# A change to a kernel

A Trainium2 kernel in raw Bass. Each change is traced through the code before it is run; then its result is given, and at the end why.

## The kernel

This version passes the check below.

~~~python
from contextlib import ExitStack
import concourse.bass as bass
from concourse import mybir
F32 = mybir.dt.float32
F32R = mybir.dt.float32r
I32 = mybir.dt.int32
U32 = mybir.dt.uint32
ALU = mybir.AluOpType
ACT = mybir.ActivationFunctionType
def bass_dlrm_tower(nc, ids, dense, tables, small_ids, small_tables, w1_pairs, w1_dense, w2, params, out):
    P = 128
    B, D = dense.shape
    NT = len(tables)
    NL = len(small_tables)
    F = NT + NL + 1
    TILES = B // P
    SLOT = 32
    NS = P // SLOT
    NQ = P // NS
    HALF = (F - 1) // 2
    KP = w1_pairs.shape[0]
    NKP = w1_pairs.shape[1]
    H1 = w1_pairs.shape[2]
    H2 = w2.shape[2]
    J1, J2 = H1 // P, H2 // P
    GF = 4
    groups = [list(range(a, min(a + GF, NT))) for a in range(0, NT, GF)]
    NG = len(groups)
    QC = 8
    NCH = NQ // QC
    QB = 4
    KR = 125
    LK = [tbl.shape[0] // KR for tbl in small_tables]
    LKMAX = max(LK)
    RAW, OH = 3, 8
    assert all(k * KR == tbl.shape[0] for k, tbl in zip(LK, small_tables))
    def onehots_before(i):
        return sum(LK[:i])
    with ExitStack() as ctx:
        def sb(name, shape, dt=F32):
            return ctx.enter_context(nc.sbuf_tensor(name, shape, dt))
        def psum(name, shape):
            return ctx.enter_context(nc.psum_tensor(name, shape, F32))
        def sem(name):
            return ctx.enter_context(nc.semaphore(name))
        ids_sb = sb("ids_sb", [P, TILES, NT], I32)
        x_sb = sb("x_sb", [P, TILES, D])
        rows = sb("rows", [P, 2, NT, D])
        small_ids_sb = sb("small_ids_sb", [P, RAW, B], I32)
        table_sb = sb("table_sb", [P, RAW, LKMAX, D])
        table_hi = sb("table_hi", [P, 2, LKMAX, D], F32R)
        table_lo = sb("table_lo", [P, 2, LKMAX, D], F32R)
        onehot = sb("onehot", [P, OH, B], F32R)
        row_no_i = sb("row_no_i", [P, len(set(LK)), LKMAX], I32)
        row_no = sb("row_no", [P, len(set(LK)), LKMAX])
        ident = sb("ident", [P, P])
        featT = sb("featT", [P, TILES, NQ, NS, SLOT])
        xT = sb("xT", [P, TILES, P])
        gram = sb("gram", [P, 2, NQ, F])
        gramT = sb("gramT", [P, 2, F + HALF, SLOT])
        pairs = sb("pairs", [P, 2, F, HALF])
        pairsT = sb("pairsT", [P, 2, NKP, P])
        w1p_sb = sb("w1p_sb", [P, NKP, H1])
        w1d_sb = sb("w1d_sb", [P, 2, H1])
        w1x = sb("w1x", [P, H1])
        w2_sb = sb("w2_sb", [P, J1, H2])
        par_sb = sb("par_sb", [P, J1 + J2 + J2])
        h1T = sb("h1T", [P, 2, J1, P])
        h2T = sb("h2T", [P, 2, J2, P])
        y_sb = sb("y_sb", [1, P, TILES])
        tr_ps = psum("tr_ps", [P, 2, GF, P])
        gram_ps = psum("gram_ps", [P, 2, 2, 512])
        mlp_ps = psum("mlp_ps", [P, 2, 512])
        ids_in, x_in, w1p_in, w1d_in, w2_in, par_in = map(sem, (
            "ids_in", "x_in", "w1p_in", "w1d_in", "w2_in", "par_in"))
        rows_in = [[sem(f"rows_in_{t}_{g}") for g in range(NG)] for t in range(TILES)]
        ident_zero, ident_ready, pad_zero = sem("ident_zero"), sem("ident_ready"), sem("pad_zero")
        w1x_ready = sem("w1x_ready")
        table_in = [sem(f"table_in_{i}") for i in range(NL)]
        small_ids_in = [sem(f"small_ids_in_{i}") for i in range(NL)]
        iota_done, row_no_ready = sem("iota_done"), sem("row_no_ready")
        hi_ready, lo_ready, onehot_made = sem("hi_ready"), sem("lo_ready"), sem("onehot_made")
        onehot_used, lookup_stored = sem("onehot_used"), sem("lookup_stored")
        tr_done = sem("tr_done")
        dense_slot, tr_stored = sem("dense_slot"), sem("tr_stored")
        gram_done = sem("gram_done")
        diag_act, diag_dve = sem("diag_act"), sem("diag_dve")
        gramT_ready, pairs_ready = sem("gramT_ready"), sem("pairs_ready")
        pairsT_done, pairsT_ready = sem("pairsT_done"), sem("pairsT_ready")
        h1_done, h1_ready = sem("h1_done"), sem("h1_ready")
        h2_done, h2_ready = sem("h2_done"), sem("h2_ready")
        y_done, y_ready, y_out = sem("y_done"), sem("y_ready"), sem("y_out")
        LAST = TILES - 1
        def h1_block(t, j):
            if t == LAST:
                return (tr_ps[:, 0, 0, :], tr_ps[:, 1, 0, :], gram_ps[:, 0, 0, 0:P], gram_ps[:, 0, 1, 0:P])[j]
            return mlp_ps[:, j % 2, (j // 2) * P:(j // 2 + 1) * P]
        def turn(t, g):
            return 1 + t * NG + g
        block = ctx.enter_context(nc.Block())
        @block.sync
        def _(sp):
            def small_table(i):
                if i >= RAW:
                    sp.wait_ge(onehot_made, onehots_before(i - RAW + 1))
                src = small_tables[i].rearrange("(p k) d -> p k d", p=KR)
                for part in (slice(0, KR // 16 * 16), slice(KR // 16 * 16, KR)):
                    sp.dma_start(table_sb[part, i % RAW, 0:LK[i], :], src[part]).then_inc(table_in[i], 16)
                every = bass.AP(small_ids.tensor, small_ids[i:i + 1, :].offset, [[0, P], [1, B]])
                sp.dma_start(small_ids_sb[:, i % RAW, :], every).then_inc(small_ids_in[i], 16)
            sp.dma_start(ids_sb[:, :, :], ids.rearrange("(p t) f -> p t f", t=TILES)).then_inc(ids_in, 16)
            small_table(0)
            sp.dma_start(x_sb[:, :, :], dense.rearrange("(p t) d -> p t d", t=TILES)).then_inc(x_in, 16)
            for i in range(1, NL):
                small_table(i)
            sp.dma_start(par_sb[:, :], params).then_inc(par_in, 16)
            sp.dma_start(w1d_sb[:, :, :], w1_dense).then_inc(w1d_in, 16)
            sp.dma_start(w1p_sb[0:KP, :, :], w1_pairs).then_inc(w1p_in, 16)
            sp.dma_start(w2_sb[:, :, :], w2).then_inc(w2_in, 16)
            sp.wait_ge(y_ready, TILES)
            sp.dma_start(out.rearrange("(a p t) o -> a p (t o)", a=1, t=TILES), y_sb[:, :, :]).then_inc(y_out, 16)
            sp.wait_ge(y_out, 16)
        @block.gpsimd
        def _(pool):
            nc.gpsimd.memset(ident[:, :], 0.0).then_inc(ident_zero, 1)
            pool.wait_ge(ident_zero, 1)
            nc.gpsimd.affine_select(out=ident[:, :], in_=ident[:, :], compare_op=ALU.not_equal, fill=1.0,
                                    base=0, pattern=[[-1, P]], channel_multiplier=1).then_inc(ident_ready, 1)
            for m, n in enumerate(sorted(set(LK))):
                last = nc.gpsimd.iota(row_no_i[:, m, :], pattern=[[1, LKMAX]], base=0, channel_multiplier=n)
            last.then_inc(iota_done, 1)
            pool.wait_ge(ids_in, 16)
            for t in range(TILES):
                for g, fs in enumerate(groups):
                    if t >= 2:
                        pool.wait_ge(tr_done, turn(t - 2, g) + 1)
                    for f in fs:
                        pool.indirect_dma_start(
                            out=rows[:, t % 2, f, :], out_offset=None, in_=tables[f][:, :],
                            in_offset=bass.IndirectOffsetOnAxis(ap=ids_sb[:, t, f:f + 1].bitcast(U32), axis=0),
                        ).then_inc(rows_in[t][g], 16)
        def store_features(copy, t, g, n):
            fs = groups[g]
            src = tr_ps[:, n % 2, 0:len(fs), :].rearrange("d f (s q) -> d f s q", s=NS)
            dst = featT[:, t, :, :, 1 + fs[0]:2 + fs[-1]].rearrange("d q s f -> d f s q")
            return copy(dst, src)
        def store_diagonal(copy, t, c, s):
            src = gram_ps[SLOT * s:SLOT * (s + 1), (t * NCH + c) % 2, :, 0:QB * NS * F]
            src = src.rearrange("p b (q r g) -> p b q r g", q=QB, r=NS)[:, :, :, s, :]
            dst = gram[SLOT * s:SLOT * (s + 1), t % 2, c * QC:(c + 1) * QC, :]
            return copy(dst.rearrange("p (b q) g -> p b q g", q=QB), src)
        @block.scalar
        def _(act):
            def features(t, g):
                n = turn(t, g)
                act.wait_ge(tr_done, n + 1)
                store_features(nc.scalar.copy, t, g, n).then_inc(tr_stored, 1)
            def diagonals(t, c):
                act.wait_ge(gram_done, t * NCH + c + 1)
                if c == 0 and t >= 2:
                    act.wait_ge(gramT_ready, t - 1)
                for s in (0, 1):
                    last = store_diagonal(nc.scalar.copy, t, c, s)
                last.then_inc(diag_act, 1)
            def hidden1(t):
                if t >= 2:
                    act.wait_ge(h2_done, J2 * (t - 1))
                for j in range(J1):
                    act.wait_ge(h1_done, t * J1 + j + 1)
                    nc.scalar.activation(h1T[:, t % 2, j, :], h1_block(t, j), ACT.Relu,
                                         bias=par_sb[:, j:j + 1]).then_inc(h1_ready, 1)
            def hidden2(t):
                if t >= 2:
                    act.wait_ge(y_done, t - 1)
                for j in range(J2):
                    act.wait_ge(h2_done, t * J2 + j + 1)
                    nc.scalar.activation(h2T[:, t % 2, j, :], mlp_ps[:, j, 0:P], ACT.Relu,
                                         bias=par_sb[:, J1 + j:J1 + j + 1]).then_inc(h2_ready, 1)
            def result(t):
                act.wait_ge(y_done, t + 1)
                nc.scalar.copy(y_sb[0:1, :, t], mlp_ps[0:1, 0, 0:P]).then_inc(y_ready, 1)
            def high_part(i):
                act.wait_ge(table_in[i], 32)
                if i >= 2:
                    act.wait_ge(onehot_used, onehots_before(i - 1))
                nc.scalar.copy(table_hi[0:KR, i % 2, 0:LK[i], :],
                               table_sb[0:KR, i % RAW, 0:LK[i], :]).then_inc(hi_ready, 1)
            def store_lookup(i):
                act.wait_ge(onehot_used, onehots_before(i + 1))
                dst = featT[:, :, :, :, 1 + NT + i].rearrange("d t q s -> d t s q")
                src = gram_ps[:, i % 2, 0, :].rearrange("d (t s q) -> d t s q", t=TILES, s=NS)
                nc.scalar.copy(dst, src).then_inc(lookup_stored, 1)
            high_part(0)
            act.wait_ge(tr_done, 1)
            act.wait_ge(dense_slot, 1)
            nc.scalar.copy(xT[:, :, :], tr_ps[:, 0, :, :]).then_inc(tr_stored, 1)
            for i in range(NL):
                if i + 1 < NL:
                    high_part(i + 1)
                store_lookup(i)
                features(i // NG, i % NG)
            for g in range(NG):
                if turn(0, g) > NL:
                    features(0, g)
            act.wait_ge(par_in, 16)
            for t in range(TILES):
                for c in range(NCH):
                    diagonals(t, c)
                    if t >= 1:
                        if c == 1:
                            hidden1(t - 1)
                        if c == 2:
                            hidden2(t - 1)
                        if c == 3:
                            result(t - 1)
                if t + 1 < TILES:
                    for g in range(NG):
                        if turn(t + 1, g) > NL:
                            features(t + 1, g)
            hidden1(LAST)
            hidden2(LAST)
            result(LAST)
        @block.vector
        def _(dve):
            def diagonals(t, c):
                dve.wait_ge(gram_done, t * NCH + c + 1)
                for s in (2, 3):
                    last = store_diagonal(nc.vector.tensor_copy, t, c, s)
                last.then_inc(diag_dve, 1)
            def arrange_pairs(t):
                dve.wait_ge(diag_dve, NCH * (t + 1))
                dve.wait_ge(diag_act, NCH * (t + 1))
                src = gram[:, t % 2, :, :].rearrange("p q g -> p g q")
                nc.vector.transpose(gramT[:, t % 2, 0:F, :], src)
                nc.vector.transpose(gramT[:, t % 2, F:F + HALF, :], src[:, 0:HALF, :]).then_inc(gramT_ready, 1)
                dve.wait_ge(gramT_ready, t + 1)
                if t >= 2:
                    dve.wait_ge(pairsT_done, t - 1)
                flat = gramT[:, t % 2, :, :].rearrange("p g f -> p (g f)")
                diag = bass.AP(flat.tensor, flat.offset + SLOT, [list(flat.ap[0]), [SLOT + 1, F], [SLOT, HALF]])
                nc.vector.tensor_copy(pairs[:, t % 2, :, :], diag).then_inc(pairs_ready, 1)
            def pairs_turned(t):
                dve.wait_ge(pairsT_done, t + 1)
                if t >= 2:
                    dve.wait_ge(h1_done, J1 * (t - 1))
                nc.vector.tensor_copy(pairsT[0:KP, t % 2, :, :],
                                      mlp_ps[0:KP, 1, 0:NKP * P].rearrange("p (c b) -> p c b", c=NKP)
                                      ).then_inc(pairsT_ready, 1)
            def low_part(i):
                dve.wait_ge(hi_ready, i + 1)
                if i >= 2:
                    dve.wait_ge(onehot_used, onehots_before(i - 1))
                nc.vector.tensor_tensor(table_lo[0:KR, i % 2, 0:LK[i], :], table_sb[0:KR, i % RAW, 0:LK[i], :],
                                        table_hi[0:KR, i % 2, 0:LK[i], :].bitcast(F32),
                                        ALU.subtract).then_inc(lo_ready, 1)
            def onehots(i):
                dve.wait_ge(small_ids_in[i], 16)
                kind = sorted(set(LK)).index(LK[i])
                for k in range(LK[i]):
                    n = onehots_before(i) + k
                    if n >= OH:
                        dve.wait_ge(onehot_used, n - OH + 1)
                    nc.vector.tensor_scalar(onehot[0:KR, n % OH, :], small_ids_sb[0:KR, i % RAW, :],
                                            row_no[0:KR, kind, k:k + 1], None,
                                            ALU.is_equal).then_inc(onehot_made, 1)
            nc.vector.memset(featT[:, :, :, :, F:SLOT], 0.0).then_inc(pad_zero, 1)
            dve.wait_ge(iota_done, 1)
            nc.vector.tensor_copy(row_no[:, :, :], row_no_i[:, :, :]).then_inc(row_no_ready, 1)
            dve.wait_ge(row_no_ready, 1)
            dve.wait_ge(tr_done, 1)
            nc.vector.tensor_copy(featT[:, :, :, :, 0].rearrange("d t q s -> d t s q"),
                                  tr_ps[:, 0, :, :].rearrange("d t (s q) -> d t s q", s=NS)).then_inc(dense_slot, 1)
            for i in range(NL):
                low_part(i)
                onehots(i)
            dve.wait_ge(w1d_in, 16)
            nc.vector.tensor_tensor(w1x[:, :], w1d_sb[:, 0, :], w1d_sb[:, 1, :], ALU.add).then_inc(w1x_ready, 1)
            for t in range(TILES):
                for c in range(NCH):
                    diagonals(t, c)
                    if t >= 1 and c == 0:
                        pairs_turned(t - 1)
                arrange_pairs(t)
            pairs_turned(LAST)
        @block.tensor
        def _(pe):
            def turn_features(t, g):
                n = turn(t, g)
                pe.wait_ge(rows_in[t][g], 16 * len(groups[g]))
                if n >= 2:
                    pe.wait_ge(tr_stored, n - 1)
                for i, f in enumerate(groups[g]):
                    last = nc.tensor.transpose(tr_ps[:, n % 2, i, :], rows[:, t % 2, f, :], ident[:, :])
                last.then_inc(tr_done, 1)
            def gram_chunk(t, c):
                m = t * NCH + c
                if m >= 2:
                    pe.wait_ge(diag_act, m - 1)
                    pe.wait_ge(diag_dve, m - 1)
                for i in range(QC):
                    q = c * QC + i
                    four = featT[:, t, q, :, :]
                    dst = gram_ps[:, m % 2, i // QB, (i % QB) * NS * F:(i % QB + 1) * NS * F]
                    last = nc.tensor.matmul(dst.rearrange("p (s f) -> p s f", s=NS),
                                            four.rearrange("d s f -> d (s f)"), four[:, :, 0:F],
                                            start=True, stop=True)
                last.then_inc(gram_done, 1)
            def turn_pairs(t):
                pe.wait_ge(pairs_ready, t + 1)
                if t >= 1:
                    pe.wait_ge(h2_ready, J2 * t)
                flat = pairs[:, t % 2, :, :].rearrange("p f k -> p (f k)")
                for c in range(NKP):
                    last = nc.tensor.transpose(mlp_ps[0:KP, 1, c * P:(c + 1) * P], flat[:, c * KP:(c + 1) * KP],
                                               ident[:, :])
                last.then_inc(pairsT_done, 1)
            def layer1_dense(t, j):
                nc.tensor.matmul(h1_block(t, j), w1x[:, j * P:(j + 1) * P], xT[:, t, :], start=True, stop=False)
            def layer1(t):
                pe.wait_ge(pairsT_ready, t + 1)
                if 1 <= t < LAST:
                    pe.wait_ge(y_ready, t)
                for j in range(J1):
                    if t < LAST:
                        if j >= 2:
                            pe.wait_ge(h1_ready, t * J1 + j - 1)
                        layer1_dense(t, j)
                    for c in range(NKP):
                        last = nc.tensor.matmul(h1_block(t, j), w1p_sb[0:KP, c, j * P:(j + 1) * P],
                                                pairsT[0:KP, t % 2, c, :], start=False, stop=(c == NKP - 1))
                    last.then_inc(h1_done, 1)
            def layer2_product(t, j, c):
                last = nc.tensor.matmul(mlp_ps[:, j, 0:P], w2_sb[:, c, j * P:(j + 1) * P],
                                        h1T[:, t % 2, c, :], start=(c == 0), stop=(c == J1 - 1))
                if c == J1 - 1:
                    last.then_inc(h2_done, 1)
            def layer2(t):
                for j in range(J2):
                    pe.wait_ge(h1_ready, t * J1 + J1 - 1 + j)
                    for c in range(J1):
                        if j == 0 and c == J1 - 1:
                            pe.wait_ge(h1_ready, (t + 1) * J1)
                        layer2_product(t, j, c)
            def layer2_last(t):
                pe.wait_ge(y_ready, t)
                for c in range(J1):
                    pe.wait_ge(h1_ready, t * J1 + c + 1)
                    for j in range(J2):
                        layer2_product(t, j, c)
            def layer3(t):
                for c in range(J2):
                    pe.wait_ge(h2_ready, t * J2 + c + 1)
                    last = nc.tensor.matmul(mlp_ps[0:1, 0, 0:P], par_sb[:, J1 + J2 + c:J1 + J2 + c + 1],
                                            h2T[:, t % 2, c, :], start=(c == 0), stop=(c == J2 - 1))
                last.then_inc(y_done, 1)
            def lookup(i):
                if i >= 2:
                    pe.wait_ge(lookup_stored, i - 1)
                pe.wait_ge(lo_ready, i + 1)
                for k in range(LK[i]):
                    n = onehots_before(i) + k
                    pe.wait_ge(onehot_made, n + 1)
                    nc.tensor.matmul(gram_ps[:, i % 2, 0, :], table_hi[0:KR, i % 2, k, :], onehot[0:KR, n % OH, :],
                                     start=(k == 0), stop=False)
                    nc.tensor.matmul(gram_ps[:, i % 2, 0, :], table_lo[0:KR, i % 2, k, :], onehot[0:KR, n % OH, :],
                                     start=False, stop=(k == LK[i] - 1)).then_inc(onehot_used, 1)
            pe.wait_ge(ident_ready, 1)
            pe.wait_ge(x_in, 16)
            for t in range(TILES):
                last = nc.tensor.transpose(tr_ps[:, 0, t, :], x_sb[:, t, :], ident[:, :])
            last.then_inc(tr_done, 1)
            for i in range(NL):
                lookup(i)
                turn_features(i // NG, i % NG)
            for g in range(NG):
                if turn(0, g) > NL:
                    turn_features(0, g)
            pe.wait_ge(pad_zero, 1)
            pe.wait_ge(lookup_stored, NL)
            pe.wait_ge(w1x_ready, 1)
            pe.wait_ge(w1p_in, 16)
            pe.wait_ge(w2_in, 16)
            pe.wait_ge(par_in, 16)
            for t in range(TILES):
                pe.wait_ge(tr_stored, turn(t, NG - 1) + 1)
                for c in range(NCH):
                    gram_chunk(t, c)
                    if t >= 1:
                        if c == 0:
                            turn_pairs(t - 1)
                        if c == 1:
                            layer1(t - 1)
                        if c == 2:
                            layer2(t - 1)
                        if c == 3:
                            layer3(t - 1)
                if t + 1 < TILES:
                    for g in range(NG):
                        if turn(t + 1, g) > NL:
                            turn_features(t + 1, g)
            pe.wait_ge(diag_act, NCH * TILES - 1)
            pe.wait_ge(diag_dve, NCH * TILES - 1)
            for j in range(J1):
                layer1_dense(LAST, j)
            turn_pairs(LAST)
            layer1(LAST)
            layer2_last(LAST)
            layer3(LAST)
def kernel(**inputs):
    import numpy as np
    import concourse.bacc as bacc
    from concourse.bass_utils import run_bass_kernel_spmd
    P = 128
    NT = 26
    SMALL = 8
    F = NT + 1
    HALF = (F - 1) // 2
    D = inputs["r_dense_features"].shape[1]
    w1 = np.asarray(inputs["W_top1"])
    H1 = w1.shape[1]
    H2 = inputs["W_top2"].shape[1]
    by_size = sorted(range(NT), key=lambda f: inputs[f"tbl_{f}"].shape[0])
    small, large = sorted(by_size[:SMALL]), sorted(by_size[SMALL:])
    slots = [0] + [1 + f for f in large + small]
    place = np.zeros((F, F), np.int64)
    iu, ju = np.triu_indices(F, k=1)
    place[iu, ju] = place[ju, iu] = D + np.arange(len(iu))
    order = np.array([place[slots[f], slots[(f + k) % F]] for f in range(F) for k in range(1, HALF + 1)])
    KP = F * HALF // 3
    w1_pairs = w1[order].reshape(3, KP, H1).transpose(1, 0, 2)
    w1_dense = np.stack([w1[0:D], w1[D + len(iu):]], axis=1)
    w2 = np.asarray(inputs["W_top2"]).reshape(-1, P, H2).transpose(1, 0, 2)
    params = np.concatenate([np.asarray(inputs[k]).reshape(-1, P).T for k in ("b_top1", "b_top2", "W_top3")], axis=1)
    ids = np.asarray(inputs["ids"])
    B = ids.shape[0]
    small_ids = ids[:, small].reshape(P, B // P, SMALL).transpose(2, 1, 0).reshape(SMALL, B)
    data = {"ids": ids[:, large], "small_ids": small_ids, "dense": inputs["r_dense_features"], "w1_pairs": w1_pairs,
            "w1_dense": w1_dense, "w2": w2, "params": params}
    data.update({f"tbl_{i}": inputs[f"tbl_{i}"] for i in range(NT)})
    nc = bacc.Bacc("TRN2", target_bir_lowering=False, num_devices=1)
    arrays, aps = {}, {}
    for name, a in data.items():
        a = np.ascontiguousarray(a)
        arrays[f"in_{name}"] = a
        aps[name] = nc.dram_tensor(f"in_{name}", a.shape, mybir.dt.from_np(a.dtype), kind="ExternalInput").ap()
    out = nc.dram_tensor("out_y", (B, 1), F32, kind="ExternalOutput").ap()
    bass_dlrm_tower(nc, aps["ids"], aps["dense"], [aps[f"tbl_{i}"] for i in large],
                    aps["small_ids"], [aps[f"tbl_{i}"] for i in small], aps["w1_pairs"], aps["w1_dense"], aps["w2"], aps["params"], out)
    r = run_bass_kernel_spmd(nc, [arrays], core_ids=[0])
    return r.results[0]["out_y"]
~~~

## The check

Each version is built for the chip and then run in the instruction-level simulator with its race detector on. The run must end, and the outputs must be finite and agree with the reference within bounds. A version can fail by a data race, a semaphore race, a deadlock, NaN or inf, wrong values, a read of memory that it has not written, or a refusal by the build. The simulator fills memory that was never written with NaN and refuses most reads of bytes that still belong to an earlier tile.

## Change 1, to the kernel above

~~~diff
--- before.py
+++ after.py
@@ -33,6 +33,7 @@
     LK = [tbl.shape[0] // KR for tbl in small_tables]
     LKMAX = max(LK)
     RAW, OH = 3, 8
+    assert LK[0] <= OH
     assert all(k * KR == tbl.shape[0] for k, tbl in zip(LK, small_tables))
     def onehots_before(i):
         return sum(LK[:i])
@@ -82,7 +83,7 @@
         hi_ready, lo_ready, onehot_made = sem("hi_ready"), sem("lo_ready"), sem("onehot_made")
         onehot_used, lookup_stored = sem("onehot_used"), sem("lookup_stored")
         tr_done = sem("tr_done")
-        dense_slot, tr_stored = sem("dense_slot"), sem("tr_stored")
+        tr_stored = sem("tr_stored")
         gram_done = sem("gram_done")
         diag_act, diag_dve = sem("diag_act"), sem("diag_dve")
         gramT_ready, pairs_ready = sem("gramT_ready"), sem("pairs_ready")
@@ -91,6 +92,7 @@
         h2_done, h2_ready = sem("h2_done"), sem("h2_ready")
         y_done, y_ready, y_out = sem("y_done"), sem("y_ready"), sem("y_out")
         LAST = TILES - 1
+        BEFORE_PAIRS = 2
         def h1_block(t, j):
             if t == LAST:
                 return (tr_ps[:, 0, 0, :], tr_ps[:, 1, 0, :], gram_ps[:, 0, 0, 0:P], gram_ps[:, 0, 1, 0:P])[j]
@@ -102,16 +104,18 @@
         def _(sp):
             def small_table(i):
                 if i >= RAW:
+                    sp.wait_ge(lo_ready, i - RAW + 1)
                     sp.wait_ge(onehot_made, onehots_before(i - RAW + 1))
+                every = bass.AP(small_ids.tensor, small_ids[i:i + 1, :].offset, [[0, P], [1, B]])
+                sp.dma_start(small_ids_sb[:, i % RAW, :], every).then_inc(small_ids_in[i], 16)
                 src = small_tables[i].rearrange("(p k) d -> p k d", p=KR)
                 for part in (slice(0, KR // 16 * 16), slice(KR // 16 * 16, KR)):
                     sp.dma_start(table_sb[part, i % RAW, 0:LK[i], :], src[part]).then_inc(table_in[i], 16)
-                every = bass.AP(small_ids.tensor, small_ids[i:i + 1, :].offset, [[0, P], [1, B]])
-                sp.dma_start(small_ids_sb[:, i % RAW, :], every).then_inc(small_ids_in[i], 16)
             sp.dma_start(ids_sb[:, :, :], ids.rearrange("(p t) f -> p t f", t=TILES)).then_inc(ids_in, 16)
             small_table(0)
+            small_table(1)
             sp.dma_start(x_sb[:, :, :], dense.rearrange("(p t) d -> p t d", t=TILES)).then_inc(x_in, 16)
-            for i in range(1, NL):
+            for i in range(2, NL):
                 small_table(i)
             sp.dma_start(par_sb[:, :], params).then_inc(par_in, 16)
             sp.dma_start(w1d_sb[:, :, :], w1_dense).then_inc(w1d_in, 16)
@@ -191,13 +195,15 @@
                 src = gram_ps[:, i % 2, 0, :].rearrange("d (t s q) -> d t s q", t=TILES, s=NS)
                 nc.scalar.copy(dst, src).then_inc(lookup_stored, 1)
             high_part(0)
-            act.wait_ge(tr_done, 1)
-            act.wait_ge(dense_slot, 1)
-            nc.scalar.copy(xT[:, :, :], tr_ps[:, 0, :, :]).then_inc(tr_stored, 1)
             for i in range(NL):
                 if i + 1 < NL:
                     high_part(i + 1)
                 store_lookup(i)
+                if i == 0:
+                    act.wait_ge(tr_done, 1)
+                    nc.scalar.copy(featT[:, :, :, :, 0].rearrange("d t q s -> d t s q"),
+                                   tr_ps[:, 0, :, :].rearrange("d t (s q) -> d t s q", s=NS))
+                    nc.scalar.copy(xT[:, :, :], tr_ps[:, 0, :, :]).then_inc(tr_stored, 1)
                 features(i // NG, i % NG)
             for g in range(NG):
                 if turn(0, g) > NL:
@@ -206,17 +212,14 @@
             for t in range(TILES):
                 for c in range(NCH):
                     diagonals(t, c)
-                    if t >= 1:
-                        if c == 1:
-                            hidden1(t - 1)
-                        if c == 2:
-                            hidden2(t - 1)
-                        if c == 3:
-                            result(t - 1)
-                if t + 1 < TILES:
-                    for g in range(NG):
-                        if turn(t + 1, g) > NL:
-                            features(t + 1, g)
+                for g in range(NG if t < LAST else 0):
+                    if turn(t + 1, g) > NL:
+                        features(t + 1, g)
+                    if g == BEFORE_PAIRS + 1:
+                        hidden1(t)
+                if t < LAST:
+                    hidden2(t)
+                    result(t)
             hidden1(LAST)
             hidden2(LAST)
             result(LAST)
@@ -267,10 +270,9 @@
             dve.wait_ge(iota_done, 1)
             nc.vector.tensor_copy(row_no[:, :, :], row_no_i[:, :, :]).then_inc(row_no_ready, 1)
             dve.wait_ge(row_no_ready, 1)
-            dve.wait_ge(tr_done, 1)
-            nc.vector.tensor_copy(featT[:, :, :, :, 0].rearrange("d t q s -> d t s q"),
-                                  tr_ps[:, 0, :, :].rearrange("d t (s q) -> d t s q", s=NS)).then_inc(dense_slot, 1)
-            for i in range(NL):
+            onehots(0)
+            low_part(0)
+            for i in range(1, NL):
                 low_part(i)
                 onehots(i)
             dve.wait_ge(w1d_in, 16)
@@ -278,10 +280,8 @@
             for t in range(TILES):
                 for c in range(NCH):
                     diagonals(t, c)
-                    if t >= 1 and c == 0:
-                        pairs_turned(t - 1)
                 arrange_pairs(t)
-            pairs_turned(LAST)
+                pairs_turned(t)
         @block.tensor
         def _(pe):
             def turn_features(t, g):
@@ -356,21 +356,29 @@
             def lookup(i):
                 if i >= 2:
                     pe.wait_ge(lookup_stored, i - 1)
+                pe.wait_ge(hi_ready, i + 1)
+                bank = gram_ps[:, i % 2, 0, :]
+                def product(part, k, n, **group):
+                    return nc.tensor.matmul(bank, part[0:KR, i % 2, k, :], onehot[0:KR, n % OH, :], **group)
+                if i == 0:
+                    for k in range(LK[0]):
+                        pe.wait_ge(onehot_made, k + 1)
+                        product(table_hi, k, k, start=(k == 0), stop=False)
                 pe.wait_ge(lo_ready, i + 1)
                 for k in range(LK[i]):
                     n = onehots_before(i) + k
-                    pe.wait_ge(onehot_made, n + 1)
-                    nc.tensor.matmul(gram_ps[:, i % 2, 0, :], table_hi[0:KR, i % 2, k, :], onehot[0:KR, n % OH, :],
-                                     start=(k == 0), stop=False)
-                    nc.tensor.matmul(gram_ps[:, i % 2, 0, :], table_lo[0:KR, i % 2, k, :], onehot[0:KR, n % OH, :],
-                                     start=False, stop=(k == LK[i] - 1)).then_inc(onehot_used, 1)
-            pe.wait_ge(ident_ready, 1)
-            pe.wait_ge(x_in, 16)
-            for t in range(TILES):
-                last = nc.tensor.transpose(tr_ps[:, 0, t, :], x_sb[:, t, :], ident[:, :])
-            last.then_inc(tr_done, 1)
+                    if i > 0:
+                        pe.wait_ge(onehot_made, n + 1)
+                        product(table_hi, k, n, start=(k == 0), stop=False)
+                    product(table_lo, k, n, start=False, stop=(k == LK[i] - 1)).then_inc(onehot_used, 1)
             for i in range(NL):
                 lookup(i)
+                if i == 0:
+                    pe.wait_ge(ident_ready, 1)
+                    pe.wait_ge(x_in, 16)
+                    for t in range(TILES):
+                        last = nc.tensor.transpose(tr_ps[:, 0, t, :], x_sb[:, t, :], ident[:, :])
+                    last.then_inc(tr_done, 1)
                 turn_features(i // NG, i % NG)
             for g in range(NG):
                 if turn(0, g) > NL:
@@ -385,19 +393,16 @@
                 pe.wait_ge(tr_stored, turn(t, NG - 1) + 1)
                 for c in range(NCH):
                     gram_chunk(t, c)
-                    if t >= 1:
-                        if c == 0:
-                            turn_pairs(t - 1)
-                        if c == 1:
-                            layer1(t - 1)
-                        if c == 2:
-                            layer2(t - 1)
-                        if c == 3:
-                            layer3(t - 1)
-                if t + 1 < TILES:
-                    for g in range(NG):
-                        if turn(t + 1, g) > NL:
-                            turn_features(t + 1, g)
+                for g in range(NG if t < LAST else 0):
+                    if turn(t + 1, g) > NL:
+                        turn_features(t + 1, g)
+                    if g == BEFORE_PAIRS:
+                        turn_pairs(t)
+                    if g == BEFORE_PAIRS + 1:
+                        layer1(t)
+                if t < LAST:
+                    layer2(t)
+                    layer3(t)
             pe.wait_ge(diag_act, NCH * TILES - 1)
             pe.wait_ge(diag_dve, NCH * TILES - 1)
             for j in range(J1):
~~~

### Trace

1. The diff in order.
   - An assert on `LK[0] <= OH`; semaphore `dense_slot` removed; `BEFORE_PAIRS = 2` added.
   - SP: `small_table` adds a wait on `lo_ready`, issues `small_ids_sb` before `table_sb`, and table 1 is issued before x.
   - ACT prologue: the dense copies into `featT` slot 0 and `xT` now follow `store_lookup(0)`.
   - ACT main loop: `hidden1/2` and `result` move to the tail of tile t.
   - DVE: the `tr_ps` read is removed, `onehots(0)` precedes `low_part(0)`, and `pairs_turned(t)` follows `arrange_pairs(t)`.
   - PE: `lookup(0)` runs all high products and then all low ones, in `gram_ps[:, 0, 0]`; the x transposes follow it; the layers of tile t move behind its own gram chunks.

2. Sizes. NT=18, NL=8, F=27, HALF=13, KP=117, NKP=3, NG=5 (groups 4,4,4,4,2), NQ=32, NCH=4. The 512-wide lookup bank viewed as (t, 4, 32) gives TILES=4. `h1_block` for the last tile has four entries and `mlp_ps[:, j, 0:P]` has two banks, so J1=4 and J2=2 are taken. `tr_ps` is 2 banks, `gram_ps` 4 and `mlp_ps` 2, eight in all. The table sizes are not printed, so `LK[0]` cannot be formed; the assert shows only that at most 8 is required.

3. SP reuse. Can table 3 overwrite slot 0 of `table_sb` too early? Its readers are `high_part(0)` on ACT and `low_part(0)` on DVE. `onehot_made` no longer covers the low read for table 0, since `onehots(0)` now comes first. The new `sp.wait_ge(lo_ready, i - RAW + 1)` is 1 at i=3, and `low_part(0)` itself waited `hi_ready` 1, so both reads are over. At i=7 it asks for 5, covering table 4, the previous user of slot 1. `small_ids_sb` is covered by `onehot_made` through `onehots(i-3)`. `table_in[i]` still collects two DMAs and is awaited at 32.

4. DVE start. `onehots(0)` needs `row_no` (waited through `row_no_ready`) and `small_ids_in[0]`. With `LK[0]` at most 8, `n >= OH` is never true, so there is no wait on PE before `low_part(0)`. `low_part(0)` then waits `hi_ready` 1, which ACT gives from `high_part(0)`. No cycle.

5. `lookup(0)`. High product k waits `hi_ready` 1 and `onehot_made` k+1; low products wait `lo_ready` 1. The bank sees `start` only at k=0 and `stop` on the last low product. Could interleaving clear the partial sum? Only this group writes the bank until the stop. By the Trainium skill's PSUM page a matmul without `first_mm` adds where bits are set, so the sum is the same set of products in another order. `onehot_used` still rises by one per k on the low product; matmuls complete in program order, as the TensorE page states, so the high read of that one-hot is over too. `high_part(2)` waits `onehots_before(1)`, that is all of lookup 0, before reusing `table_hi` slot 0.

6. Dense copies. PE raises `tr_done` to 1 after `lookup(0)`, then `turn_features(0, 0)` uses bank 1 and raises it to 2. ACT reaches `act.wait_ge(tr_done, 1)` after `store_lookup(0)`, which needs only `lookup(0)`. Does the first copy, carrying no increment, leave bank 0 open to overwrite? `turn_features(0, 1)` has n=2 and waits `tr_stored` 1, set by the following `xT` copy; the skill states ScalarE's queue is strict FIFO, and both copies are on it. DVE no longer reads that bank, so the `dense_slot` wait has nothing left to order. `featT` slot 0 is first read by `gram_chunk(0, 0)` after `tr_stored` 6: one for dense plus turns 1 to 5. The copy's shapes are 4-D fp32 PSUM to SBUF, legal on ACT.

7. Feature order. The prologue does turns 1 to 8, meaning (0,0..4) and (1,0..2). In the main loop t=0 does only g=3,4 (turns 9,10), on both PE and ACT; t=1 and t=2 do all five. At g=3 PE runs `turn_features(t+1, 3)` and then `layer1(t)`; ACT runs `features(t+1, 3)` and then `hidden1(t)`. At t=0, turn 9 waits `tr_stored` 8, available. Group 4 is turn 10 and waits 9, the store of turn 8, before `hidden1`. No blocking. Pool for tile 2 waits `tr_done` of tile 0's turns, and tile 3 of tile 1's; both precede PE's need for those rows.

8. Deadlock through the pairs. At t=0 PE finishes four gram chunks, then `turn_pairs(0)` waits `pairs_ready` 1. DVE needs `diag_act` 4, and ACT gives all four before its feature loop. DVE then waits `pairsT_done` 1 in `pairs_turned(0)`, given by that same `turn_pairs`; `layer1(0)` waits `pairsT_ready` 1. At t=2 `pairs_turned` waits `h1_done` 4, long past. At t=3 the loop `range(0)` skips the layers and the tail calls `turn_pairs(LAST)`, matching DVE's last trip.

9. `mlp_ps` banks. Layer 1 writes j=0,2 in bank 0 and j=1,3 in bank 1. Does PE write a bank ACT is reading? j=2 waits `h1_ready` t·4+1, j=3 waits t·4+2. DVE's read of bank 1 is finished by the `pairsT_ready` wait. `layer2` j=0 writes bank 0 after t·4+3 and j=1 writes bank 1 after t·4+4. `layer3` writes bank 0 after `h2_ready` t·2+1. Next, `turn_pairs(1)` writes bank 1 after `h2_ready` 2, and `layer1(1)` writes bank 0 after `y_ready` 1. Every turn of ownership has a wait.

10. Last tile. `layer1_dense(LAST)` writes both `tr_ps` banks, drained by `tr_stored` 21 before the chunks, and `gram_ps` slot 0, drained by `diag_act` and `diag_dve` at 15 (m=14). `layer2_last` waits `y_ready` 3, reached since ACT ran `result(2)` before tile 3.

11. SBUF reuse. `h1T` waits `h2_done`, `h2T` waits `y_done`, and `pairs` waits `pairsT_done` t-1. For `gramT` at t=2, `pairs_turned(1)` has already waited `pairsT_done` 2, itself after the copy that read the slot. ACT's `gram` rewrite waits `gramT_ready` t-1.

12. Nothing found stays open except the unprinted value of `LK[0]` against 8. The riskiest new access is SP's reload of `table_sb` after the one-hot order changed, and `sp.wait_ge(lo_ready, i - RAW + 1)` closes it. The forecast is that the version passes.

Verdict before the run: it passes the check (chance of passing: 91 in 100).

### Result

The version passed the check.

## Why change 1 passed

A near version failed with a data race:

~~~text
RaceCondition: Single-core race (core 0)
WRITE(table_sb) without proper synchronization with prior op READ(table_sb) which is DVE instruction #11, but this WRITE is only synchronized with DVE instructions through #10. The current op is SDMA packets on HWDGE queue of SP (qSPDynamicHW) engines 0,1,2,3,4,5,6,7,8,9,10,11,12,13,14,15 (#12 on engine 0).
Prior Instruction I-535 : DVE TensorTensor wait:S[hi_ready]>=1 out=[dt.float32r@table_lo_set:[[2048, 125], [1, 1024]]] in=[dt.float32@table_sb_set:[[3072, 125], [1, 1024]], dt.float32@table_hi_set:[[2048, 125], [1, 1024]]] op=AluOpType.subtract  update:S[lo_ready]++1
[cut]
~~~

From that version to this one:

~~~diff
--- before.py
+++ after.py
@@ -105,4 +105,5 @@
             def small_table(i):
                 if i >= RAW:
+                    sp.wait_ge(lo_ready, i - RAW + 1)
                     sp.wait_ge(onehot_made, onehots_before(i - RAW + 1))
                 every = bass.AP(small_ids.tensor, small_ids[i:i + 1, :].offset, [[0, P], [1, B]])
~~~

The riskiest edit puts `onehots(0)` before `low_part(0)` on DVE. In the earlier kernel `low_part(0)` came first. SP's `sp.wait_ge(onehot_made, onehots_before(i - RAW + 1))` therefore also stood behind the read of `table_sb` by the subtract. After the swap, table 0's last one-hot increments `onehot_made` before the subtract has run. At i=3, SP reloads slot 0 of `table_sb`. What keeps this right is `sp.wait_ge(lo_ready, i - RAW + 1)`, here 1, raised by that subtract.

The near version lacks only this line, and its message fits. The prior read is DVE instruction #11, the subtract with `S[hi_ready]>=1`. The SP write is ordered only through #10. Counting the DVE queue gives the memset, the `row_no` copy and eight one-hots, ten in all, then the subtract. Eight is `LK[0]`, because the subtract covers 1024 elements and the `table_sb` row step of 3072 is 3 × 8 × 128.

The deciding rule comes from the code and the message: a DMA that reuses a slot last read by another engine's compute instruction must wait for a semaphore value that shows that read complete, here the one that the reader itself raises. The ACT read is covered too, since the subtract waited on `hi_ready`.

On a chip. No chip run of this version is shown, and a pass in the simulator leaves that open.

The trace in hindsight. The forecast was right. Step 3 decided it: it saw that `onehot_made` no longer covers the low read of table 0 and closed that with the new `lo_ready` wait, 1 at i=3, which the near version's race confirms. Step 2 took J1=4 and J2=2 from printed shapes and left `LK[0]` open. The near version's message gives 8, so the assert holds with no margin and step 4's claim that no `onehot_used` wait precedes `low_part(0)` stands. The pass also settles, for the checker only, step 6's reliance on the second ACT copy's increment to cover the first copy.

To carry over. When two instructions on one engine swap places, find each wait elsewhere that relied on the later one's semaphore to cover the earlier one's read, and check that the slot's reuse now waits on the read that moved to the back.
